# A change to a kernel

A Trainium2 kernel in Tile. Each change is traced through the code before it is run; then its result is given, and at the end why.

## The inputs

From the reference program:

~~~python
kernel_name = 'mk_seq_preln_d2_jaxref_r8_7569d6'
~~~

The reference program's inputs, by name, type and shape:

~~~text
L0_attn_x: float32 [4, 512, 256]
L0_attn_slope_rate: float32 [16, 1, 1]
L0_attn_W_qkvu: float32 [1024, 256]
L0_attn_W_out: float32 [256, 256]
L0_ffn_SU_ug: float32 [256]
L0_ffn_SU_dp: float32 [1024]
L0_ffn_Wscale_ug: float32 [2048]
L0_ffn_Wscale_dp: float32 [256]
L0_ffn_W_up: float32 [1024, 256]
L0_ffn_W_gate: float32 [1024, 256]
L0_ffn_W_down: float32 [256, 1024]
L1_attn_Wq: float32 [256, 256]
L1_attn_Wk: float32 [64, 256]
L1_attn_Wv: float32 [64, 256]
L1_attn_Wo: float32 [256, 256]
L1_ffn_ln_w: float32 [256]
L1_ffn_ff_ln_w: float32 [256]
L1_ffn_wq: float32 [256, 2048]
L1_ffn_wk: float32 [256, 512]
L1_ffn_wv: float32 [256, 512]
L1_ffn_wo: float32 [2048, 256]
L1_ffn_wg: float32 [256, 16]
L1_ffn_w1: float32 [16, 256, 256]
L1_ffn_w3: float32 [16, 256, 256]
L1_ffn_w2: float32 [16, 256, 256]
~~~

## The kernel

This version passes the check below. Parts that the changes do not touch are left out, as marked.

~~~python
from contextlib import ExitStack
import numpy as np
import concourse.bass as bass
import concourse.tile as tile
from concourse import mybir
from concourse._compat import with_exitstack
from concourse.masks import make_identity
F32 = mybir.dt.float32
AF = mybir.ActivationFunctionType
ALU = mybir.AluOpType
AX = mybir.AxisListType
P = 128
B = 4
S = 512
D = 256
NT = S // P
KC = D // P
EPS_LN = 1e-5
EPS_LIN = 1e-6
EPS_RMS = 1e-5
TOP_K = 4
NEXP = 16
C_COLS = {}
# ... lines 24 to 39 left out
C_N = _at
S_COLS = {}
# ... lines 42 to 51 left out
):
    S_COLS[_name] = slice(_at, _at + _n)
    _at += _n
S_N = _at
R_NAMES = ("q3", "kcos3", "ksin3", "qcos4", "qsin4", "kcos4", "ksin4")
@with_exitstack
def kernel_body(
    ctx: ExitStack,
    tc: tile.TileContext,
    x: bass.AP,
    consts: bass.AP,
    rope: bass.AP,
    small: bass.AP,
    w_qk: bass.AP,
    w_vu: bass.AP,
    w_lo: bass.AP,
    w_ug: bass.AP,
    w_dn: bass.AP,
    w_q3: bass.AP,
    w_kv3: bass.AP,
    w_o3: bass.AP,
    w_q4: bass.AP,
    w_k4: bass.AP,
    w_v4: bass.AP,
    w_o4: bass.AP,
    w_g: bass.AP,
    w_exp: bass.AP,
    out: bass.AP,
):
    nc = tc.nc
    xv = x.rearrange("b (t p) d -> (b t) p d", p=P)
    ov = out.rearrange("b (t p) d -> (b t) p d", p=P)
    cp = ctx.enter_context(tc.tile_pool(name="const", bufs=1))
    xp = ctx.enter_context(tc.tile_pool(name="resid", bufs=1))
    stat = ctx.enter_context(tc.tile_pool(name="stat", bufs=4))
    early = ExitStack()
    common = early.enter_context(tc.tile_pool(name="common", bufs=2, side="right"))
    pool_of = {}
    def open_psum(stack, name):
        pool_of["ps"] = stack.enter_context(
            tc.tile_pool(name=name, bufs=2, space=bass.MemoryType.PSUM)
        )
    open_psum(early, "ps")
    def psum2(name):
        return pool_of["ps"].tile([P, 2, 512], F32, tag="wide", bufs=2, name=name)
    def psum1(name):
        return pool_of["ps"].tile([P, 512], F32, tag="one", bufs=4, name=name)
    xt = [xp.tile([P, D], F32, tag=f"x{i}", name=f"x{i}") for i in range(B * NT)]
    cst = cp.tile([P, C_N], F32, tag="cst", name="cst")
    sml = cp.tile([P, S_N], F32, tag="sml", name="sml")
    for i in range(NT):
        nc.sync.dma_start(out=xt[i], in_=xv[i])
    nc.scalar.dma_start(out=cst, in_=consts)
    nc.scalar.dma_start(out=sml, in_=small)
    ident = cp.tile([P, P], F32, tag="ident", name="ident")
    make_identity(nc, ident)
    eps_ln = cp.tile([P, 1], F32, tag="eps_ln", name="eps_ln")
    nc.gpsimd.memset(eps_ln, EPS_LN)
    eps_lin = cp.tile([P, 1], F32, tag="eps_lin", name="eps_lin")
    nc.gpsimd.memset(eps_lin, EPS_LIN)
    eps_rms = cp.tile([P, 1], F32, tag="eps_rms", name="eps_rms")
    nc.gpsimd.memset(eps_rms, EPS_RMS)
    def C(name):
        return cst[:, C_COLS[name]]
    def SM(name):
        return sml[:, S_COLS[name]]
    w3 = ExitStack()
    wp3 = w3.enter_context(tc.tile_pool(name="w_a1", bufs=1, side="right"))
    wq3 = wp3.tile([P, KC, 512], F32, tag="wq3", name="wq3")
    wkv3 = wp3.tile([P, KC, 320], F32, tag="wkv3", name="wkv3")
    wo3 = wp3.tile([P, 4, D], F32, tag="wo3", name="wo3")
    rtab3 = wp3.tile([P, 3, S], F32, tag="rtab3", name="rtab3")
    tops = [wp3.tile([P, P], F32, tag=f"top{i}", name=f"top{i}") for i in range(2 * NT)]
    for top in tops:
        nc.gpsimd.memset(top, 0.0)
    latest = {}
    def transposed_pair(dst, col, srcs, scale=None):
        pt = psum1("pt").rearrange("p (c n) -> p c n", c=KC)
        for i, src in enumerate(srcs):
            for c in range(KC):
                nc.tensor.transpose(
                    pt[:, c, i * P : (i + 1) * P], src[:, c * P : (c + 1) * P], ident
                )
        if scale is None:
            nc.vector.tensor_copy(dst[:, :, col : col + 2 * P], pt)
        else:
            for c in range(KC):
                nc.vector.tensor_scalar_mul(
                    dst[:, c, col : col + 2 * P], pt[:, c, :], scale[:, c : c + 1]
                )
    def inv_root(var, eps, n, scale=1.0):
        root = stat.tile([P, n], F32, tag="root", name="root")
        latest["root"] = nc.scalar.activation(
            root, var, AF.Sqrt, bias=eps, scale=scale
        )
        inv = stat.tile([P, n], F32, tag="inv", name="inv")
        nc.vector.reciprocal(inv, root)
        return inv
    def layernorm(b, pool, tag, bufs):
        mv = stat.tile([P, NT, 2], F32, tag="mv", name="mv")
        for t in range(NT):
            st = stat.tile([P, 6], F32, tag="bn", name="bn")
            nc.vector.bn_stats(st, xt[b * NT + t])
            nc.vector.bn_aggr(mv[:, t, :], st)
        inv = inv_root(mv[:, :, 1], eps_ln, NT)
        tiles = []
        for t in range(NT):
            xn = pool.tile([P, D], F32, tag=tag, bufs=bufs, name=tag)
            nc.vector.tensor_scalar(
                xn, xt[b * NT + t], mv[:, t, 0:1], inv[:, t : t + 1],
                ALU.subtract, ALU.mult,
            )
            tiles.append(xn)
        return tiles
    def layernorm_T(b):
        tiles = layernorm(b, common, "xn", 6)
        xnT = common.tile([P, KC, S], F32, tag="xnT", name="xnT")
        for t in range(0, NT, 2):
            transposed_pair(xnT, t * P, tiles[t : t + 2])
        return xnT
    def project(dst, w, cols, srcT, tok):
        n = w.shape[1]
        for c in range(n):
            nc.tensor.matmul(
                dst, lhsT=w[:, c, cols], rhs=srcT[:, c, tok],
                start=(c == 0), stop=(c == n - 1),
            )
    def project_tok(dst, srcT, tok, w, cols, chunks=None):
        chunks = list(range(w.shape[1])) if chunks is None else chunks
        for i, c in enumerate(chunks):
            nc.tensor.matmul(
                dst, lhsT=srcT[:, i, tok], rhs=w[:, c, cols],
                start=(i == 0), stop=(i == len(chunks) - 1),
            )
    def tok(t):
        return slice(t * P, (t + 1) * P)
    with ExitStack() as l0:
        wp = l0.enter_context(tc.tile_pool(name="w_l0", bufs=1))
        wqk = wp.tile([P, KC, 512], F32, tag="wqk", name="wqk")
        wvu = wp.tile([P, KC, 512], F32, tag="wvu", name="wvu")
        wlo = wp.tile([P, KC, D], F32, tag="wlo", name="wlo")
        wug = [
            wp.tile([P, KC, 512], F32, tag=f"wug{n}", name=f"wug{n}") for n in range(4)
        ]
        wdn = wp.tile([P, 8, D], F32, tag="wdn", name="wdn")
        wtmp = wp.tile([P, 8, D], F32, tag="wtmp", name="wtmp")
# ... lines 198 to 209 left out
        with ExitStack() as a0:
            ap0 = a0.enter_context(tc.tile_pool(name="a0", bufs=2))
            tb = a0.enter_context(tc.tile_pool(name="a0_tab", bufs=1))
            nst = tb.tile([P, 16], F32, tag="nst", name="nst")
            nc.vector.tensor_scalar_mul(nst, SM("slope_tok"), -1.0)
            nsf = tb.tile([P, 2], F32, tag="nsf", name="nsf")
            nc.vector.tensor_scalar_mul(nsf, SM("slope_feat"), -1.0)
            decay = tb.tile([P, 4, 2, 2, P], F32, tag="decay", name="decay")
# ... lines 218 to 229 left out
            qdec = tb.tile([P, 2, P], F32, tag="qdec", name="qdec")
# ... lines 231 to 234 left out
            kdec = tb.tile([P, 16], F32, tag="kdec", name="kdec")
            nc.scalar.activation(kdec, nst, AF.Exp, scale=C("karr"))
            bdec = tb.tile([P, 2], F32, tag="bdec", name="bdec")
            nc.scalar.activation(bdec, nsf, AF.Exp, scale=float(P))
            for b in range(B):
                xnT = layernorm_T(b)
                qs = ap0.tile([P, 2, S], F32, tag="qs", name="qs")
                ks = ap0.tile([P, 2, S], F32, tag="ks", name="ks")
# ... lines 243 to 250 left out
                q2 = ap0.tile([P, 2, 2, S], F32, tag="q2", name="q2")
# ... lines 252 to 255 left out
                qd = ap0.tile([P, 2, S], F32, tag="qd", name="qd")
# ... lines 257 to 263 left out
                ouT = ap0.tile([P, KC, S], F32, tag="ouT", name="ouT")
                ssq = stat.tile([P, NT], F32, tag="ssq", name="ssq")
                state = None
                ous = []
                for t in range(NT):
                    pv = psum1("pv")
                    project_tok(pv, xnT, tok(t), wvu, slice(0, 512))
                    vu = ap0.tile([P, 512], F32, tag="vu", name="vu", bufs=3)
                    nc.scalar.copy(vu, pv)
                    sm = []
                    for half in range(2):
# ... lines 275 to 284 left out
                        s = ap0.tile([P, 2, 2, 2, P], F32, tag="sm", name="sm", bufs=4)
# ... lines 286 to 312 left out
                    if t < NT - 1:
# ... lines 314 to 318 left out
                        kd = ap0.tile([P, D], F32, tag="kd", name="kd")
# ... lines 320 to 333 left out
                        new = ap0.tile([P, 2, P], F32, tag="state", name="state", bufs=3)
# ... lines 335 to 345 left out
                    junk = common.tile([P, D], F32, tag="junk", name="junk")
# ... lines 347 to 349 left out
                    ou = ap0.tile([P, D], F32, tag="ou", name="ou", bufs=4)
# ... lines 351 to 362 left out
        with ExitStack() as f0:
            fp = f0.enter_context(tc.tile_pool(name="f0", bufs=2))
            su_ug = wp.tile([P, 2], F32, tag="su_ug", name="su_ug")
            nc.vector.tensor_scalar_mul(su_ug, SM("su_ug"), 1.0 / 16.0)
            su_dp = wp.tile([P, 8], F32, tag="su_dp", name="su_dp")
# ... lines 368 to 381 left out
            for h in (1, 2, 4):
# ... lines 383 to 386 left out
                for i, op in ((0, ALU.add), (1, ALU.subtract)):
                    for n in range(4 // h):
                        nc.gpsimd.tensor_tensor(
                            dv[:, n, i], sv[:, n, 0], sv[:, n, 1], op
                        )
                src, dst = dst, src
            wde = wp.tile([P, 8, D], F32, tag="wde", name="wde")
            for a in range(0, 8, 2):
                ph = psum1("phd").rearrange("p (i d) -> p i d", i=2)
                nc.tensor.matmul(
                    ph, lhsT=C("hpos"), rhs=src[:, a : a + 2, :], start=True, stop=True
                )
                for i in range(2):
# ... lines 400 to 404 left out
            for b in range(B):
                xnT = layernorm_T(b)
                hT = fp.tile([P, 8, S], F32, tag="hT", name="hT")
                for m in range(8):
                    pgu = psum2("pgu")
                    for i, col in ((0, 1024 + m * P), (1, m * P)):
                        project(
                            pgu[:, i, :], wug[col // 512],
                            slice(col % 512, col % 512 + P), xnT, slice(0, S),
                        )
                    g = fp.tile([P, S], F32, tag="g", name="g", bufs=3)
                    nc.scalar.activation(
                        g, pgu[:, 0, :], AF.Silu, scale=ws[:, 8 + m : 9 + m]
                    )
                    nc.vector.scalar_tensor_tensor(
# ... lines 420 to 422 left out
                for t in range(NT):
                    py = psum1("py")
                    project_tok(py[:, :D], hT, tok(t), wde, slice(0, D))
                    xi = xt[b * NT + t]
                    nc.vector.tensor_tensor(xi, py[:, :D], xi, ALU.add)
    wp1 = ctx.enter_context(tc.tile_pool(name="w_l1", bufs=1))
    rtab = wp1.tile([P, 4, S], F32, tag="rtab", name="rtab")
    nc.sync.dma_start(out=rtab, in_=rope[:, 3:, :])
    def R(name):
        i = R_NAMES.index(name)
        return rtab3[:, i, :] if i < 3 else rtab[:, i - 3, :]
    wq4 = wp1.tile([P, KC, 2048], F32, tag="wq4", name="wq4")
    wk4 = wp1.tile([P, KC, 512], F32, tag="wk4", name="wk4")
    wv4 = wp1.tile([P, KC, 512], F32, tag="wv4", name="wv4")
    wo4 = wp1.tile([P, 16, D], F32, tag="wo4", name="wo4")
    wg = wp1.tile([P, KC, NEXP], F32, tag="wg", name="wg")
    nc.sync.dma_start(out=wk4, in_=w_k4)
    nc.sync.dma_start(out=wv4, in_=w_v4)
    for c in range(KC):
        nc.sync.dma_start(out=wq4[:, c, :], in_=w_q4[:, c, :])
    nc.sync.dma_start(out=wo4, in_=w_o4)
    nc.sync.dma_start(out=wg, in_=w_g)
    h2 = wp1.tile([P, KC, B * S], F32, tag="h2", name="h2")
    mvs = wp1.tile([P, B * NT, 2], F32, tag="mvs", name="mvs")
    zinv = wp1.tile([P, B * NT], F32, tag="zinv", name="zinv")
    hinv = wp1.tile([P, B * NT], F32, tag="hinv", name="hinv")
    wt = wp1.tile([P, B * NT, NEXP], F32, tag="wt", name="wt")
    parity = [0]
    def next_tops():
        parity[0] ^= 1
        return tops[NT * parity[0] : NT * parity[0] + NT]
    def maxima_T(top, pool):
        pm = psum1("pm")
        for t in range(NT):
            nc.tensor.transpose(pm[:, tok(t)], top[t], ident)
        mT = pool.tile([P, S], F32, tag="mT", name="mT")
        nc.vector.tensor_copy(mT, pm)
        return mT
    def rows(g):
        return slice(32 * g, 32 * g + 32)
    with ExitStack() as a1:
        ap1 = a1.enter_context(tc.tile_pool(name="a1", bufs=2))
        v1s = []
        for i in range(2):
            v1 = ap1.tile([P, NT, 4, 32], F32, tag=f"v1_{i}", bufs=1, name=f"v1_{i}")
            nc.gpsimd.memset(v1, 1.0)
            v1s.append(v1)
        halves = [i + 16 if i < 16 else i for i in range(32)]
        for b in range(B):
            xnT = layernorm_T(b)
            qr = ap1.tile([P, 4, S], F32, tag="qr", name="qr")
            for j in range(4):
                pq = psum1("pq")
                project(pq, wq3, slice(j * P, (j + 1) * P), xnT, slice(0, S))
                nc.vector.tensor_tensor(qr[:, j, :], pq, R("q3"), ALU.mult)
            parts = []
            for i, name in ((0, "kcos3"), (1, "ksin3")):
                pk = psum1("pk3")
                project(pk, wkv3, slice(i * P, (i + 1) * P), xnT, slice(0, S))
                part = ap1.tile([P, S], F32, tag=f"kpart{i}", bufs=1, name=f"kpart{i}")
                nc.vector.tensor_tensor(part, pk, R(name), ALU.mult)
                parts.append(part)
            kr = ap1.tile([P, S], F32, tag="kr", name="kr")
            nc.gpsimd.tensor_tensor(kr, parts[0], parts[1], ALU.add)
            pv = psum1("pv3").rearrange("p (t n) -> p t n", t=NT)
            for t in range(NT):
                project_tok(pv[:, t, :64], xnT, tok(t), wkv3, slice(256, 320))
            v1 = v1s[b % 2]
            for g in range(4):
                nc.vector.tensor_copy(v1[:, :, g, :16], pv[:, :, g * 16 : (g + 1) * 16])
            top = next_tops()
            for t in range(NT):
                for j in range(4):
                    for half in range(2):
                        sc = psum2("sc")
                        for i in range(2):
                            g = 2 * half + i
                            nc.tensor.matmul(
                                sc[:, i, :], lhsT=qr[rows(g), j, tok(t)],
                                rhs=kr[rows(g), :], start=True, stop=True,
                            )
                        nc.vector.tensor_reduce(
                            top[t].rearrange("p (g n) -> p g n", n=32)[
                                :, 2 * half : 2 * half + 2, j
                            ],
                            sc, AX.X, ALU.max,
                        )
            mT = maxima_T(top, ap1)
            aoT = ap1.tile([P, 4, S], F32, tag="aoT", bufs=1, name="aoT")
            for j in range(4):
                oT = psum1("oT")
                for c in range(NT):
                    pTs = []
                    for half in range(2):
                        sT = psum2("sT")
                        for i in range(2):
                            g = 2 * half + i
                            nc.tensor.matmul(
                                sT[:, i, :], lhsT=kr[rows(g), tok(c)],
                                rhs=qr[rows(g), j, :], start=True, stop=False,
                            )
                        for i in range(2):
                            g = 2 * half + i
                            nc.tensor.matmul(
                                sT[:, i, :], lhsT=C("sel")[rows(g), j * P : (j + 1) * P],
                                rhs=mT[rows(g), :], start=False, stop=True,
                            )
                        pT = ap1.tile([P, 2, S], F32, tag="pT", name="pT", bufs=4)
                        nc.scalar.activation(pT, sT, AF.Exp)
                        pTs.append(pT)
                    for g in range(4):
                        nc.tensor.matmul(
                            oT[rows(g), :], lhsT=v1[:, c, g, :],
                            rhs=pTs[g // 2][:, g % 2, :],
                            start=(c == 0), stop=(c == NT - 1),
                        )
                sums = ap1.tile([P, S], F32, tag="sums", bufs=1, name="sums")
                nc.vector.stream_shuffle(sums, oT, halves)
                nc.vector.reciprocal(sums, sums)
                nc.vector.tensor_tensor(aoT[:, j, :], oT, sums, ALU.mult)
            for t in range(NT):
                py = psum1("py")
                project_tok(py[:, :D], aoT, tok(t), wo3, slice(0, D))
                xi = xt[b * NT + t]
                nc.vector.tensor_tensor(xi, py[:, :D], xi, ALU.add)
                st = stat.tile([P, 6], F32, tag="bn", name="bn")
                nc.vector.bn_stats(st, xi)
                nc.vector.bn_aggr(mvs[:, b * NT + t, :], st)
    inv = inv_root(mvs[:, :, 1], eps_ln, B * NT)
    nc.vector.tensor_copy(zinv, inv)
    msq = stat.tile([P, B * NT], F32, tag="msq", name="msq")
    nc.vector.tensor_tensor(msq, zinv, zinv, ALU.mult)
    nc.vector.tensor_tensor(msq, msq, mvs[:, :, 1], ALU.mult)
    inv = inv_root(msq, eps_rms, B * NT)
    nc.vector.tensor_tensor(hinv, inv, zinv, ALU.mult)
    w3.close()
    early.close()
    with ExitStack() as a2:
        a2.enter_context(tc.manual_schedule())
        with tc.issue_after(latest["root"].ins):
            nc.scalar.preload_act_table_set("natural_log_exp_and_others")
        ap2 = a2.enter_context(tc.tile_pool(name="a2", bufs=2))
        psu = a2.enter_context(
            tc.tile_pool(name="ps_a2", bufs=6, space=bass.MemoryType.PSUM)
        )
        def unit(name):
            return psu.tile([P, 512], F32, tag="u", bufs=6, name=name)
        NQ = 2 * B
        NS = 4 * NQ
        hTs, zs, krs, vss, qrs, lots, mTs, oTs, pvs, pend = ({} for _ in range(10))
        def norm_rows(b):
            hTs[b] = ap2.tile([P, KC, S], F32, tag="hT", bufs=2, name="hT")
            hn = []
            for t in range(NT):
                i = b * NT + t
                h = ap2.tile([P, D], F32, tag="hn", bufs=4, name="hn")
                nc.gpsimd.tensor_scalar(
                    h, xt[i], mvs[:, i, 0:1], hinv[:, i : i + 1],
                    ALU.subtract, ALU.mult,
                )
                hn.append(h)
            return hn
        def normed(b):
            zs[b] = ap2.tile([P, NT, D], F32, tag="z", bufs=2, name="z")
            for t in range(NT):
                i = b * NT + t
                nc.gpsimd.tensor_scalar(
                    zs[b][:, t, :], xt[i], mvs[:, i, 0:1], zinv[:, i : i + 1],
                    ALU.subtract, ALU.mult,
                )
        def turn(dst, col, srcs, scale):
            pt = unit("pt").rearrange("p (c n) -> p c n", c=KC)
            for i, src in enumerate(srcs):
                for c in range(KC):
                    nc.tensor.transpose(
                        pt[:, c, i * P : (i + 1) * P], src[:, c * P : (c + 1) * P], ident
                    )
            for c in range(KC):
                nc.vector.tensor_scalar_mul(
                    dst[:, c, col : col + 2 * P], pt[:, c, :], scale[:, c : c + 1]
                )
        def rope_part(w, base, i, hT, cos, sin):
            pr = unit("pr")
            project(pr, w, slice((base + i) * P, (base + i + 1) * P), hT, slice(0, S))
            parts = []
            for name in (cos, sin):
                part = ap2.tile([P, S], F32, tag=f"rope{i}{name[1:]}", bufs=1, name="rope")
                nc.vector.tensor_tensor(part, pr, R(name), ALU.mult)
                parts.append(part)
            return parts
        def rope_join(dst, lo, hi):
            nc.gpsimd.tensor_tensor(dst[:, 0, :], lo[0], hi[1], ALU.subtract)
            nc.gpsimd.tensor_tensor(dst[:, 1, :], hi[0], lo[1], ALU.add)
        def q_lo(s):
            q, j = divmod(s, 4)
            pend[s] = rope_part(
                wq4, 8 * (q % 2) + 2 * j, 0, hTs[q // 2], "qcos4", "qsin4"
            )
        def q_hi(s):
            q, j = divmod(s, 4)
            hi = rope_part(
                wq4, 8 * (q % 2) + 2 * j, 1, hTs[q // 2], "qcos4", "qsin4"
            )
            qr = ap2.tile([P, 2, S], F32, tag="qr4", bufs=6, name="qr4")
            rope_join(qr, pend.pop(s), hi)
            qrs[s] = qr
        def keys_lo(q):
            pend["k"] = rope_part(wk4, 2 * (q % 2), 0, hTs[q // 2], "kcos4", "ksin4")
        def keys_hi(q):
            hi = rope_part(wk4, 2 * (q % 2), 1, hTs[q // 2], "kcos4", "ksin4")
            kr = ap2.tile([P, 2, S], F32, tag="kr4", bufs=3, name="kr4")
            rope_join(kr, pend.pop("k"), hi)
            krs[q] = kr
        def values(q, half):
            if half == 0:
                vss[q] = ap2.tile([P, NT, 256], F32, tag="vs4", bufs=2, name="vs4")
            pv = unit("pv4").rearrange("p (t n) -> p t n", t=2)
            for i in range(2):
                project_tok(
                    pv[:, i, :], hTs[q // 2], tok(2 * half + i), wv4,
                    slice(256 * (q % 2), 256 * (q % 2) + 256),
                )
            nc.scalar.copy(vss[q][:, 2 * half : 2 * half + 2, :], pv)
        def out_proj(s, half):
            q, j = divmod(s, 4)
            py = unit("py4").rearrange("p (t n) -> p t n", t=2)
            for i in range(2):
                project_tok(
                    py[:, i, :], oTs[s], tok(2 * half + i), wo4, slice(0, D),
                    chunks=[8 * (q % 2) + 2 * j, 8 * (q % 2) + 2 * j + 1],
                )
            z = zs[q // 2][:, 2 * half : 2 * half + 2, :]
            nc.vector.tensor_tensor(z, py, z, ALU.add)
        def row_fill(s, ts):
            q, j = divmod(s, 4)
            if j == 0 and ts == (3,):
                for name in ("mx", "nm", "sm"):
                    lots[q, name] = ap2.tile(
# ... lines 661 to 678 left out
            for g in range(4):
                masked = ap2.tile([P, S], F32, tag="masked", bufs=4, name="masked")
# ... lines 681 to 692 left out
            return out
        def row_sums(s, parts):
            q, j = divmod(s, 4)
            for t, g, masked in parts:
                nc.scalar.activation(
                    masked, masked, AF.Exp, bias=lots[q, "nm"][:, t, g, j : j + 1],
                    accum_out=lots[q, "sm"][:, t, g, j : j + 1],
                )
        def row_logs(q):
            ls = stat.tile([P, NT, 4, 4], F32, tag="ls", bufs=2, name="ls")
            nc.scalar.activation(ls, lots[q, "sm"], AF.Ln)
            top = tops4[q % 2]
            nc.gpsimd.tensor_tensor(
                top.rearrange("p t (g n) -> p t g n", n=32)[:, :, :, :4],
                lots[q, "mx"], ls, ALU.add,
            )
        def logs_T(q):
            pm = unit("pm4")
            for t in range(NT):
                nc.tensor.transpose(pm[:, tok(t)], tops4[q % 2][:, t, :], ident)
            mT = ap2.tile([P, S], F32, tag="mT", bufs=1, name="mT")
            nc.vector.tensor_copy(mT, pm)
            mTs[q] = mT
# ... lines 716 to 737 left out
        def col_exp(fill):
            cs, us = fill
            pT = ap2.tile([P, 4, S], F32, tag="pT4", bufs=2, name="pT4")
# ... lines 741 to 743 left out
            for c in cs:
# ... lines 745 to 748 left out
                at += S - c * P
            return cs, pT
        def weigh(s, probs):
            q = s // 4
            cs, pT = probs
            if cs == (0,):
                pvs[s] = [
                    psu.tile([P, 512], F32, tag=f"po{k}", bufs=1, name="po4")
                    for k in range(2)
                ]
            for k in range(2):
                at = 0
                for c in cs:
                    n = S - c * P
                    for g in range(4):
                        nc.tensor.matmul(
                            pvs[s][k][rows(g), c * P :],
                            lhsT=vss[q][:, c, g * 64 + 32 * k : g * 64 + 32 * k + 32],
                            rhs=pT[:, g, at : at + n],
                            start=(c == 0), stop=(cs == (2,)),
                        )
                    at += n
        def weighed(s):
            oT = ap2.tile([P, 2, S], F32, tag="oT4", bufs=1, name="oT4")
            for k in range(2):
                nc.vector.tensor_copy(oT[:, k, :], pvs[s][k])
            del pvs[s]
            oTs[s] = oT
        def route(b):
            z = zs[b]
            st = {}
            def squares():
                ssq = stat.tile([P, NT], F32, tag="ssq", name="ssq")
                for t in range(NT):
                    junk = ap2.tile([P, D], F32, tag="hn", bufs=4, name="junk")
                    nc.scalar.activation(
                        junk, z[:, t, :], AF.Square, accum_out=ssq[:, t : t + 1]
                    )
                v = stat.tile([P, NT], F32, tag="rt_v", name="rt_v")
                nc.vector.tensor_scalar(
                    v, ssq, 1.0 / D, EPS_RMS, ALU.mult, ALU.add
                )
                y = stat.tile([P, NT], F32, tag="rt_y", name="rt_y")
                nc.scalar.activation(y, v, AF.Ln)
                nc.scalar.activation(y, y, AF.Exp, scale=-0.5)
                r = stat.tile([P, NT], F32, tag="rt_r", name="rt_r")
                nc.vector.tensor_tensor(r, y, y, ALU.mult)
                nc.vector.tensor_tensor(r, r, v, ALU.mult)
                nc.vector.tensor_scalar(r, r, -0.5, 1.5, ALU.mult, ALU.add)
                nc.vector.tensor_tensor(r, r, y, ALU.mult)
                st["inv"] = r
            def scale():
                st["hn"] = []
                for t in range(NT):
                    h = ap2.tile([P, D], F32, tag="hn", bufs=4, name="hn")
                    nc.gpsimd.tensor_scalar(
                        h, z[:, t, :], st["inv"][:, t : t + 1], None, ALU.mult
                    )
                    st["hn"].append(h)
            def turn_half(half):
                turn(
                    h2, b * S + 2 * half * P, st["hn"][2 * half : 2 * half + 2],
                    SM("ff_ln_w"),
                )
            def logits():
                pl = unit("pl").rearrange("p (t n) -> p t n", t=NT)
                for t in range(NT):
                    project_tok(
                        pl[:, t, :NEXP], h2, slice(b * S + t * P, b * S + (t + 1) * P),
                        wg, slice(0, NEXP),
                    )
                st["lg"] = ap2.tile([P, NT, NEXP], F32, tag="lg", bufs=1, name="lg")
                nc.vector.tensor_copy(st["lg"], pl[:, :, :NEXP])
                st["rank"] = ap2.tile([P, NT, NEXP], F32, tag="rank", bufs=1, name="rank")
            def residual():
                for t in range(NT):
                    xi = xt[b * NT + t]
                    nc.gpsimd.tensor_tensor(xi, xi, z[:, t, :], ALU.add)
            def ranks(half):
                ts = slice(2 * half, 2 * half + 2)
                shape = [P, 2, NEXP, NEXP]
                lg = st["lg"][:, ts, :]
                mine = lg.unsqueeze(3).to_broadcast(shape)
                other = lg.unsqueeze(2).to_broadcast(shape)
                above = ap2.tile(shape, F32, tag="above", bufs=1, name="above")
                nc.vector.tensor_tensor(above, other, mine, ALU.is_gt)
                same = ap2.tile(shape, F32, tag="same", bufs=1, name="same")
# ... lines 836 to 841 left out
                st["above"] = above
            def count(half):
                nc.vector.tensor_reduce(
                    st["rank"][:, 2 * half : 2 * half + 2, :], st["above"], AX.X, ALU.add
                )
            def gates():
                lg = st["lg"]
                sel = ap2.tile([P, NT, NEXP], F32, tag="selx", bufs=1, name="selx")
                nc.vector.tensor_scalar(sel, st["rank"], float(TOP_K), None, ALU.is_lt)
                mx = stat.tile([P, NT], F32, tag="mx", name="mx")
                nc.vector.tensor_reduce(mx, lg, AX.X, ALU.max)
                ex = ap2.tile([P, NT, NEXP], F32, tag="ex", bufs=1, name="ex")
# ... lines 854 to 858 left out
                den = stat.tile([P, NT], F32, tag="den", name="den")
                nc.vector.tensor_reduce(den, ex, AX.X, ALU.add)
                rden = stat.tile([P, NT], F32, tag="rden", name="rden")
# ... lines 862 to 872 left out
        for i in range(2):
            top = ap2.tile([P, NT, P], F32, tag=f"top4_{i}", bufs=1, name="top4")
# ... lines 875 to 877 left out
        def extra():
            if soon or later:
                (soon or later).pop(0)()
        def fresh(b):
            hn = []
            return [
                lambda: hn.extend(norm_rows(b)),
                lambda: turn(hTs[b], 0, hn[:2], SM("ln_w")),
                lambda: turn(hTs[b], 2 * P, hn[2:], SM("ln_w")),
            ]
        for piece in fresh(0):
# ... lines 889 to 891 left out
        last = None
# ... lines 893 to 951 left out
        for piece in route(B - 1):
            piece()
    with ExitStack() as m1:
        open_psum(m1, "ps_m1")
        ep = m1.enter_context(tc.tile_pool(name="m1", bufs=2))
        wep = m1.enter_context(tc.tile_pool(name="w_exp", bufs=2))
        for e in range(NEXP):
            we = wep.tile([P, 6, D], F32, tag="we", name="we")
            nc.sync.dma_start(out=we, in_=w_exp[e])
            for b in range(B):
# ... lines 962 to 965 left out
                g = ep.tile([P, 2, S], F32, tag="eg", name="eg")
# ... lines 967 to 970 left out
                aT = ep.tile([P, 2, S], F32, tag="aT", name="aT")
# ... lines 972 to 1025 left out
def _chunks(w):
    k, n = w.shape
    return np.ascontiguousarray(w.reshape(k // P, P, n).transpose(1, 0, 2))
def _cols(v):
    return np.asarray(v).reshape(-1, P).T
def _arrays(i):
# ... lines 1032 to 1051 left out
    half = np.where(row < 16, row, (row - 16 + 8) % 16)
    q3 = np.concatenate([(4 * grp + j) * 16 + half for j in range(4)])
# ... lines 1054 to 1076 left out
    wo3 = np.where(np.tile(row < 16, 4)[:, None], a["L1_attn_Wo"].T[o3], np.float32(0))
# ... lines 1078 to 1105 left out
def kernel(**inputs):
# ... lines 1107 to 1110 left out
    for name, a in _arrays(inputs).items():
        a = np.ascontiguousarray(a)
        arrays[f"in_{name}_dram"] = a
        args.append(
            nc.dram_tensor(
# ... lines 1116 to 1118 left out
    args.append(nc.dram_tensor("out_0_dram", (B, S, D), F32, kind="ExternalOutput").ap())
# ... lines 1120 to 1124 left out
~~~

## The check

Each version is built for the chip and then run in the instruction-level simulator with its race detector on. The run must end, and the outputs must be finite and agree with the reference within bounds. A version can fail by a data race, a semaphore race, a deadlock, NaN or inf, wrong values, a read of memory that it has not written, or a refusal by the build. The simulator fills memory that was never written with NaN and refuses most reads of bytes that still belong to an earlier tile. Tile gives a tile its slot at its first write; tiles of one tag take their slots in the order in which the code first writes them, while other ready work may be reordered; a deadlock over slots is found when the kernel is built. The race detector takes semaphore waits and drains, with what follows from them, as order. Queue order serves between TensorE's matmuls and transposes, except in the row-tile case below; on another engine it does not order a compute instruction's write after an earlier compute instruction's read, whatever the distance. It also counts as data races, when nothing orders them, two engines on one PSUM bank and 32-partition quadrant, reads included; two matmuls from different row tiles of one tiling mode into one bank and quadrant; and two Pool instructions in which different Q7 cores both read or both write the same 16 partitions, the cores being counted from each operand's start partition. A wait on an engine's compute instruction covers its earlier compute instructions. Most reads of SBUF or PSUM bytes last written under another tensor's name are refused, padding included.

## Change 1, to the kernel above

~~~diff
--- before.py
+++ after.py
@@ -85,13 +85,14 @@
     xp = ctx.enter_context(tc.tile_pool(name="resid", bufs=1))
     stat = ctx.enter_context(tc.tile_pool(name="stat", bufs=4))
     early = ExitStack()
-    common = early.enter_context(tc.tile_pool(name="common", bufs=2, side="right"))
+    common = early.enter_context(tc.tile_pool(name="common", bufs=2))
     pool_of = {}
     def open_psum(stack, name):
         pool_of["ps"] = stack.enter_context(
             tc.tile_pool(name=name, bufs=2, space=bass.MemoryType.PSUM)
         )
-    open_psum(early, "ps")
+    banks = ExitStack()
+    open_psum(banks, "ps")
     def psum2(name):
         return pool_of["ps"].tile([P, 2, 512], F32, tag="wide", bufs=2, name=name)
     def psum1(name):
@@ -121,6 +122,8 @@
     wkv3 = wp3.tile([P, KC, 320], F32, tag="wkv3", name="wkv3")
     wo3 = wp3.tile([P, 4, D], F32, tag="wo3", name="wo3")
     rtab3 = wp3.tile([P, 3, S], F32, tag="rtab3", name="rtab3")
+    amv = wp3.tile([P, B * NT, 2], F32, tag="amv", name="amv")
+    ainv = wp3.tile([P, B * NT], F32, tag="ainv", name="ainv")
     tops = [wp3.tile([P, P], F32, tag=f"top{i}", name=f"top{i}") for i in range(2 * NT)]
     for top in tops:
         nc.gpsimd.memset(top, 0.0)
@@ -147,6 +150,18 @@
         inv = stat.tile([P, n], F32, tag="inv", name="inv")
         nc.vector.reciprocal(inv, root)
         return inv
+    def inv_root_log(var, eps, n, scale=1.0):
+        v = stat.tile([P, n], F32, tag="rt_v", name="rt_v")
+        nc.vector.tensor_scalar(v, var, scale, eps, ALU.mult, ALU.add)
+        y = stat.tile([P, n], F32, tag="rt_y", name="rt_y")
+        nc.scalar.activation(y, v, AF.Ln)
+        nc.scalar.activation(y, y, AF.Exp, scale=-0.5)
+        r = stat.tile([P, n], F32, tag="rt_r", name="rt_r")
+        nc.vector.tensor_tensor(r, y, y, ALU.mult)
+        nc.vector.tensor_tensor(r, r, v, ALU.mult)
+        nc.vector.tensor_scalar(r, r, -0.5, 1.5, ALU.mult, ALU.add)
+        nc.vector.tensor_tensor(r, r, y, ALU.mult)
+        return r
     def layernorm(b, pool, tag, bufs):
         mv = stat.tile([P, NT, 2], F32, tag="mv", name="mv")
         for t in range(NT):
@@ -425,6 +440,12 @@
                     project_tok(py[:, :D], hT, tok(t), wde, slice(0, D))
                     xi = xt[b * NT + t]
                     nc.vector.tensor_tensor(xi, py[:, :D], xi, ALU.add)
+                    st = stat.tile([P, 6], F32, tag="bn", name="bn")
+                    nc.vector.bn_stats(st, xi)
+                    nc.vector.bn_aggr(amv[:, b * NT + t, :], st)
+                inv = inv_root(amv[:, b * NT : (b + 1) * NT, 1], eps_ln, NT)
+                nc.vector.tensor_copy(ainv[:, b * NT : (b + 1) * NT], inv)
+    early.close()
     wp1 = ctx.enter_context(tc.tile_pool(name="w_l1", bufs=1))
     rtab = wp1.tile([P, 4, S], F32, tag="rtab", name="rtab")
     nc.sync.dma_start(out=rtab, in_=rope[:, 3:, :])
@@ -447,120 +468,191 @@
     zinv = wp1.tile([P, B * NT], F32, tag="zinv", name="zinv")
     hinv = wp1.tile([P, B * NT], F32, tag="hinv", name="hinv")
     wt = wp1.tile([P, B * NT, NEXP], F32, tag="wt", name="wt")
-    parity = [0]
-    def next_tops():
-        parity[0] ^= 1
-        return tops[NT * parity[0] : NT * parity[0] + NT]
-    def maxima_T(top, pool):
-        pm = psum1("pm")
-        for t in range(NT):
-            nc.tensor.transpose(pm[:, tok(t)], top[t], ident)
-        mT = pool.tile([P, S], F32, tag="mT", name="mT")
-        nc.vector.tensor_copy(mT, pm)
-        return mT
     def rows(g):
         return slice(32 * g, 32 * g + 32)
+    banks.close()
     with ExitStack() as a1:
+        a1.enter_context(tc.manual_schedule())
+        with tc.issue_after(latest["root"].ins):
+            nc.scalar.preload_act_table_set("natural_log_exp_and_others")
         ap1 = a1.enter_context(tc.tile_pool(name="a1", bufs=2))
+        psa = a1.enter_context(
+            tc.tile_pool(name="ps_a1", bufs=7, space=bass.MemoryType.PSUM)
+        )
+        def unit1(name):
+            return psa.tile([P, 512], F32, tag="u", bufs=7, name=name)
         v1s = []
         for i in range(2):
             v1 = ap1.tile([P, NT, 4, 32], F32, tag=f"v1_{i}", bufs=1, name=f"v1_{i}")
             nc.gpsimd.memset(v1, 1.0)
             v1s.append(v1)
-        halves = [i + 16 if i < 16 else i for i in range(32)]
-        for b in range(B):
-            xnT = layernorm_T(b)
-            qr = ap1.tile([P, 4, S], F32, tag="qr", name="qr")
-            for j in range(4):
-                pq = psum1("pq")
-                project(pq, wq3, slice(j * P, (j + 1) * P), xnT, slice(0, S))
-                nc.vector.tensor_tensor(qr[:, j, :], pq, R("q3"), ALU.mult)
-            parts = []
-            for i, name in ((0, "kcos3"), (1, "ksin3")):
-                pk = psum1("pk3")
-                project(pk, wkv3, slice(i * P, (i + 1) * P), xnT, slice(0, S))
-                part = ap1.tile([P, S], F32, tag=f"kpart{i}", bufs=1, name=f"kpart{i}")
-                nc.vector.tensor_tensor(part, pk, R(name), ALU.mult)
-                parts.append(part)
-            kr = ap1.tile([P, S], F32, tag="kr", name="kr")
-            nc.gpsimd.tensor_tensor(kr, parts[0], parts[1], ALU.add)
-            pv = psum1("pv3").rearrange("p (t n) -> p t n", t=NT)
+        to_sums = [i + 16 if i < 16 else i for i in range(32)]
+        xnTs, qr1, kr1, mT1, ao1, pv1 = ({} for _ in range(6))
+        def rows_of(b):
+            tiles = []
             for t in range(NT):
-                project_tok(pv[:, t, :64], xnT, tok(t), wkv3, slice(256, 320))
-            v1 = v1s[b % 2]
+                i = b * NT + t
+                xn = ap1.tile([P, D], F32, tag="xn1", bufs=4, name="xn1")
+                nc.gpsimd.tensor_scalar(
+                    xn, xt[i], amv[:, i, 0:1], ainv[:, i : i + 1],
+                    ALU.subtract, ALU.mult,
+                )
+                tiles.append(xn)
+            xnTs[b] = ap1.tile([P, KC, S], F32, tag="xnT1", name="xnT1")
+            return tiles
+        def turn1(b, half, srcs):
+            pt = unit1("pt1").rearrange("p (c n) -> p c n", c=KC)
+            for i, src in enumerate(srcs):
+                for c in range(KC):
+                    nc.tensor.transpose(
+                        pt[:, c, i * P : (i + 1) * P], src[:, c * P : (c + 1) * P], ident
+                    )
+            nc.scalar.copy(xnTs[b][:, :, 2 * half * P : 2 * (half + 1) * P], pt)
+        def queries1(b, j):
+            pq = unit1("pq")
+            project(pq, wq3, slice(j * P, (j + 1) * P), xnTs[b], slice(0, S))
+            qr1[b, j] = ap1.tile([P, S], F32, tag="qr", bufs=7, name="qr")
+            nc.vector.tensor_tensor(qr1[b, j], pq, R("q3"), ALU.mult)
+        kparts = {}
+        def keys1(b, i):
+            pk = unit1("pk3")
+            project(pk, wkv3, slice(i * P, (i + 1) * P), xnTs[b], slice(0, S))
+            part = ap1.tile([P, S], F32, tag=f"kpart{i}", bufs=1, name=f"kpart{i}")
+            nc.vector.tensor_tensor(part, pk, R(("kcos3", "ksin3")[i]), ALU.mult)
+            kparts[i] = part
+            if i == 1:
+                kr1[b] = ap1.tile([P, S], F32, tag="kr", bufs=3, name="kr")
+                nc.gpsimd.tensor_tensor(kr1[b], kparts[0], kparts[1], ALU.add)
+        def values1(b):
+            pv = unit1("pv3").rearrange("p (t n) -> p t n", t=NT)
+            for t in range(NT):
+                project_tok(pv[:, t, :64], xnTs[b], tok(t), wkv3, slice(256, 320))
+            nc.scalar.copy(
+                v1s[b % 2][:, :, :, :16],
+                pv[:, :, :64].rearrange("p t (g d) -> p t g d", g=4),
+            )
+        def row_fill1(b, j, t):
+            top = tops[NT * (b % 2) + t]
             for g in range(4):
-                nc.vector.tensor_copy(v1[:, :, g, :16], pv[:, :, g * 16 : (g + 1) * 16])
-            top = next_tops()
+                sc = unit1("sc")
+                nc.tensor.matmul(
+                    sc, lhsT=qr1[b, j][rows(g), tok(t)], rhs=kr1[b][rows(g), :],
+                    start=True, stop=True,
+                )
+                nc.vector.tensor_reduce(
+                    top[:, 32 * g + j : 32 * g + j + 1], sc, AX.X, ALU.max
+                )
+        def maxima1(b):
+            pm = unit1("pm")
             for t in range(NT):
-                for j in range(4):
-                    for half in range(2):
-                        sc = psum2("sc")
-                        for i in range(2):
-                            g = 2 * half + i
-                            nc.tensor.matmul(
-                                sc[:, i, :], lhsT=qr[rows(g), j, tok(t)],
-                                rhs=kr[rows(g), :], start=True, stop=True,
-                            )
-                        nc.vector.tensor_reduce(
-                            top[t].rearrange("p (g n) -> p g n", n=32)[
-                                :, 2 * half : 2 * half + 2, j
-                            ],
-                            sc, AX.X, ALU.max,
-                        )
-            mT = maxima_T(top, ap1)
-            aoT = ap1.tile([P, 4, S], F32, tag="aoT", bufs=1, name="aoT")
-            for j in range(4):
-                oT = psum1("oT")
-                for c in range(NT):
-                    pTs = []
-                    for half in range(2):
-                        sT = psum2("sT")
-                        for i in range(2):
-                            g = 2 * half + i
-                            nc.tensor.matmul(
-                                sT[:, i, :], lhsT=kr[rows(g), tok(c)],
-                                rhs=qr[rows(g), j, :], start=True, stop=False,
-                            )
-                        for i in range(2):
-                            g = 2 * half + i
-                            nc.tensor.matmul(
-                                sT[:, i, :], lhsT=C("sel")[rows(g), j * P : (j + 1) * P],
-                                rhs=mT[rows(g), :], start=False, stop=True,
-                            )
-                        pT = ap1.tile([P, 2, S], F32, tag="pT", name="pT", bufs=4)
-                        nc.scalar.activation(pT, sT, AF.Exp)
-                        pTs.append(pT)
-                    for g in range(4):
-                        nc.tensor.matmul(
-                            oT[rows(g), :], lhsT=v1[:, c, g, :],
-                            rhs=pTs[g // 2][:, g % 2, :],
-                            start=(c == 0), stop=(c == NT - 1),
-                        )
-                sums = ap1.tile([P, S], F32, tag="sums", bufs=1, name="sums")
-                nc.vector.stream_shuffle(sums, oT, halves)
-                nc.vector.reciprocal(sums, sums)
-                nc.vector.tensor_tensor(aoT[:, j, :], oT, sums, ALU.mult)
-            for t in range(NT):
-                py = psum1("py")
-                project_tok(py[:, :D], aoT, tok(t), wo3, slice(0, D))
-                xi = xt[b * NT + t]
-                nc.vector.tensor_tensor(xi, py[:, :D], xi, ALU.add)
-                st = stat.tile([P, 6], F32, tag="bn", name="bn")
-                nc.vector.bn_stats(st, xi)
-                nc.vector.bn_aggr(mvs[:, b * NT + t, :], st)
-    inv = inv_root(mvs[:, :, 1], eps_ln, B * NT)
-    nc.vector.tensor_copy(zinv, inv)
-    msq = stat.tile([P, B * NT], F32, tag="msq", name="msq")
-    nc.vector.tensor_tensor(msq, zinv, zinv, ALU.mult)
-    nc.vector.tensor_tensor(msq, msq, mvs[:, :, 1], ALU.mult)
-    inv = inv_root(msq, eps_rms, B * NT)
-    nc.vector.tensor_tensor(hinv, inv, zinv, ALU.mult)
+                nc.tensor.transpose(pm[:, tok(t)], tops[NT * (b % 2) + t], ident)
+            mT1[b] = ap1.tile([P, S], F32, tag="mT", name="mT")
+            nc.vector.tensor_copy(mT1[b], pm)
+        def col_fill1(b, j, c):
+            us = [unit1("sT") for _ in range(4)]
+            for g in range(4):
+                nc.tensor.matmul(
+                    us[g], lhsT=kr1[b][rows(g), tok(c)], rhs=qr1[b, j][rows(g), :],
+                    start=True, stop=False,
+                )
+            for g in range(4):
+                nc.tensor.matmul(
+                    us[g], lhsT=C("sel")[rows(g), j * P : (j + 1) * P],
+                    rhs=mT1[b][rows(g), :], start=False, stop=True,
+                )
+            pT = ap1.tile([P, 4, S], F32, tag="pT", bufs=3, name="pT")
+            for g in range(4):
+                nc.scalar.activation(pT[:, g, :], us[g], AF.Exp)
+            return pT
+        def weigh1(b, j, c, pT):
+            if c == 0:
+                pv1[b, j] = psa.tile([P, 512], F32, tag="oT", bufs=1, name="oT")
+            for g in range(4):
+                nc.tensor.matmul(
+                    pv1[b, j][rows(g), :], lhsT=v1s[b % 2][:, c, g, :],
+                    rhs=pT[:, g, :], start=(c == 0), stop=(c == NT - 1),
+                )
+        def sums1(b, j):
+            if j == 0:
+                ao1[b] = ap1.tile([P, 4, S], F32, tag="aoT", name="aoT")
+            raw = ap1.tile([P, S], F32, tag="raw", name="raw")
+            nc.scalar.copy(raw, pv1.pop((b, j)))
+            sums = ap1.tile([P, S], F32, tag="sums", bufs=1, name="sums")
+            nc.vector.stream_shuffle(sums, raw, to_sums)
+            return raw, sums
+        def normalise1(b, j, raw, sums):
+            r = ap1.tile([P, S], F32, tag="r1", bufs=1, name="r1")
+            nc.scalar.activation(r, sums, AF.Ln)
+            nc.scalar.activation(r, r, AF.Exp, scale=-1.0)
+            nc.gpsimd.tensor_tensor(sums, sums, r, ALU.mult)
+            nc.gpsimd.tensor_scalar(sums, sums, -1.0, 2.0, ALU.mult, ALU.add)
+            nc.gpsimd.tensor_tensor(raw, raw, r, ALU.mult)
+            nc.gpsimd.tensor_tensor(ao1[b][:, j, :], raw, sums, ALU.mult)
+        def out_proj1(b, t):
+            py = unit1("py3")
+            project_tok(py[:, :D], ao1[b], tok(t), wo3, slice(0, D))
+            xi = xt[b * NT + t]
+            nc.vector.tensor_tensor(xi, py[:, :D], xi, ALU.add)
+            st = stat.tile([P, 6], F32, tag="bn", name="bn")
+            nc.vector.bn_stats(st, xi)
+            nc.vector.bn_aggr(mvs[:, b * NT + t, :], st)
+        def fresh1(b):
+            xn = []
+            return [
+                lambda: (xn.extend(rows_of(b)), turn1(b, 0, xn[:2])),
+                lambda: turn1(b, 1, xn[2:]),
+                lambda: keys1(b, 0),
+                lambda: keys1(b, 1),
+                lambda: queries1(b, 0),
+            ]
+        fill1 = []
+        def extra1():
+            if fill1:
+                fill1.pop(0)()
+        for piece in fresh1(0):
+            piece()
+        last = held = None
+        for s in range(-4, 4 * B + 1):
+            b, j = divmod(s, 4)
+            if j == 1 and b + 2 < B:
+                fill1.extend(fresh1(b + 2))
+            if j == 1 and b + 1 < B:
+                fill1.append(lambda b=b: values1(b + 1))
+            if j == 1 and 0 < b:
+                fill1.extend([lambda t=t, b=b: out_proj1(b - 1, t) for t in range(NT)])
+            for i in range(NT):
+                if b + 1 < B:
+                    row_fill1(b + 1, j, i)
+                if i == 0 and b + 1 < B and j < 3:
+                    queries1(b + 1, j + 1)
+                elif i == 0 and j == 0 and 0 <= b < B:
+                    maxima1(b)
+                else:
+                    extra1()
+                if i == 0 and j == 0 and 0 <= b < B and b + 1 < B:
+                    maxima1(b)
+                if held is not None and i == 1:
+                    normalise1(*held)
+                    held = None
+                pT = col_fill1(b, j, i) if 0 <= b < B else None
+                if last is not None:
+                    weigh1(*last)
+                    if last[2] == NT - 1:
+                        held = last[:2] + sums1(*last[:2])
+                last = (b, j, i, pT) if pT is not None else None
+        assert held is None
+        for t in range(NT):
+            out_proj1(B - 1, t)
+        inv = inv_root_log(mvs[:, :, 1], EPS_LN, B * NT)
+        nc.vector.tensor_copy(zinv, inv)
+        msq = stat.tile([P, B * NT], F32, tag="msq", name="msq")
+        nc.vector.tensor_tensor(msq, zinv, zinv, ALU.mult)
+        nc.vector.tensor_tensor(msq, msq, mvs[:, :, 1], ALU.mult)
+        inv = inv_root_log(msq, EPS_RMS, B * NT)
+        nc.vector.tensor_tensor(hinv, inv, zinv, ALU.mult)
     w3.close()
-    early.close()
     with ExitStack() as a2:
         a2.enter_context(tc.manual_schedule())
-        with tc.issue_after(latest["root"].ins):
-            nc.scalar.preload_act_table_set("natural_log_exp_and_others")
         ap2 = a2.enter_context(tc.tile_pool(name="a2", bufs=2))
         psu = a2.enter_context(
             tc.tile_pool(name="ps_a2", bufs=6, space=bass.MemoryType.PSUM)
@@ -784,19 +876,7 @@
                     nc.scalar.activation(
                         junk, z[:, t, :], AF.Square, accum_out=ssq[:, t : t + 1]
                     )
-                v = stat.tile([P, NT], F32, tag="rt_v", name="rt_v")
-                nc.vector.tensor_scalar(
-                    v, ssq, 1.0 / D, EPS_RMS, ALU.mult, ALU.add
-                )
-                y = stat.tile([P, NT], F32, tag="rt_y", name="rt_y")
-                nc.scalar.activation(y, v, AF.Ln)
-                nc.scalar.activation(y, y, AF.Exp, scale=-0.5)
-                r = stat.tile([P, NT], F32, tag="rt_r", name="rt_r")
-                nc.vector.tensor_tensor(r, y, y, ALU.mult)
-                nc.vector.tensor_tensor(r, r, v, ALU.mult)
-                nc.vector.tensor_scalar(r, r, -0.5, 1.5, ALU.mult, ALU.add)
-                nc.vector.tensor_tensor(r, r, y, ALU.mult)
-                st["inv"] = r
+                st["inv"] = inv_root_log(ssq, EPS_RMS, NT, scale=1.0 / D)
             def scale():
                 st["hn"] = []
                 for t in range(NT):
~~~

### Trace

1. The diff in order.
   - `common` loses `side="right"`. The first PSUM pool moves to its own stack `banks`.
   - `amv` and `ainv` (128 B and 64 B) join `w_a1`. `inv_root_log` is added in `stat`, with tags rt_v, rt_y and rt_r.
   - The f0 tail gains bn statistics, an `inv_root` and a copy to `ainv`. `early.close()` moves before `w_l1`.
   - `next_tops` and `maxima_T` go. `banks.close()` precedes a1.
   - a1 becomes a manual schedule: PSUM `u` x7 and `oT` x1; SBUF xn1 x4, xnT1 x2, qr x7, kr x3, mT x2, pT x3, aoT x2, raw x2, sums, r1.
   - The final roots use Ln/Exp. The preload leaves a2. `route` calls `inv_root_log`.

2. Pool nesting. The left stack is const, resid, stat, common, then w_l0 with a0 or f0. l0 exits before `early.close()`, so common is on top when it closes and `w_l1` opens afterwards. The right side holds only w_a1, closed by `w3.close()` after a1. In PSUM, `banks.close()` precedes ps_a1, which leaves before ps_a2. No call to `layernorm_T`, `psum1` or `psum2` is printed between those closes and `open_psum(m1, ...)`. The nesting is last-in-first-out.

3. PSUM count: `u` is [P, 512] F32, one bank, x7; `oT` adds one. Eight banks exactly, as the chip has.

4. SBUF in bytes. a1 is v1 4096, xn1 4096, xnT1 8192, qr 14336, kparts 4096, kr 6144, mT 4096, pT 24576, aoT 16384, raw 4096, sums 2048, r1 2048 = 94208. w_a1 is 4096+2560+4096+6144+4096+192 = 21184. w_l1 is about 66960 and resid 16384. That makes 198736 before const and stat, leaving about 14,100 of about 212,800. The passing a2, from its printed tags (hT 8192, hn 4096, z 8192, rope 8192, qr4 24576, kr4 12288, vs4 8192, lots 1536, masked 8192, mT 2048, pT4 16384, oT4 4096, top4 4096, route tiles about 5120), reaches about 115200; with w_l1 and resid, 198544. The two peaks differ by about 200 B; stat grows by about 384 B as rt_* go from 16 to 64 B. C_N and S_N are left out, so the absolute sum cannot be formed. The nearness to a phase that fits is evidence, leaving a small open risk.

5. The f0 tail. Is `amv` complete before use? `bn_aggr(amv[:, b * NT + t, :], st)` covers indices 0 to 15, and `ainv` gets four columns per b. `rows_of(b)` reads `amv[:, i, 0:1]` and `ainv[:, i : i + 1]` for exactly these. The bn, root and inv tags now make layernorm(b+1) take slots after FFN(b). FFN(b) needs nothing from b+1, so no cycle arises; overlap may shrink.

6. Driver, first trips. `fresh1(0)` gives xnT, kr and qr(0,0). s=-4: row_fill1(0,0,0), then queries (0,1). s=-3 queues fresh1(1) and values1(0); i=0 gives queries (0,2), and three pieces follow. s=-2: queries (0,3), then keys1(1,1), queries (1,0), values1(0). s=-1 finds the list empty. At s=0 kr(1), qr(1,0), v1 and the four maxima columns of batch 0 exist; `maxima1(0)` runs at i=0 before `col_fill1(0,0,0)`. Every producer stands ahead.

7. A middle trip, s=5 (b=1, j=1): five fresh pieces, values1(2), four out_proj1(0), ten in all. Room is 3 at s=5, 3 at s=6, 4 at s=7: ten. keys1(3,1) is piece 4, at s=6 i=1, and queries (3,0) piece 5, at s=6 i=2; row_fill1(3,0,...) starts at s=8. The list is drained just in time.

8. Can qr with seven slots block itself under a fixed order? The eighth tile is (1,3) at s=2 and needs (0,0), last read by col_fill1(0,0,3) at s=0. The ninth, (2,0), at s=2 i=2, needs (0,1), done at s=1. The eleventh, (2,2), at s=5 needs (0,3), done at s=3. The thirteenth, (3,0), at s=6 needs (1,1), done at s=5. Each release precedes its claim.

9. Other slots. kr(3) at s=6 takes kr(0), last read at s=3. xnT1 of batch 3 at s=5 takes batch 1's, last read by values1(1) at s=2 i=3. pT has at most two live of three. aoT of batch 2 is written at s=9, after out_proj1(0) at s=7. `oT` is copied by `nc.scalar.copy(raw, pv1.pop((b, j)))` at i=0; the next `weigh1` with c=0 comes at i=1. No claim precedes its release in code order.

10. Aliasing across batches. v1s[0] is rewritten by values1(2) at s=6, while weigh1(0,3,3) is at s=4 i=0. tops of batch 2 are written from s=4 and maxima1(0) read them at s=0. Row fills at s=4b write the other parity from the one maxima1(b) transposes. The uncovered top columns still hold `nc.gpsimd.memset(top, 0.0)`.

11. PE row tiles. Each `sc` and each `us[g]` owns a bank, and both matmuls into `us[g]` use rows(g), so no two row tiles meet in a bank undivided. A bank changes row tile only after its DVE or ACT reader, which waited on the earlier matmul. `weigh1` contracts all 128 partitions; its g differ by column tile and quadrant. The PSUM page of the Trainium skill makes such groups in different quadrants independent, so each start clears only its own. `project_tok` groups in pv3 and py3 complete one after another.

12. Operands. Pool works on raw, sums, r1, xt, amv and ainv, all SBUF. PSUM readers are ACT and DVE, F32. `values1` reads only the 64 written columns per t. `stream_shuffle` reads `raw`, fully written. Pointer scalars are [P, 1] F32.

13. Arithmetic. r = exp(-ln s); raw*r*(2 - s*r) is one Newton step for 1/s. `to_sums` maps rows 0-15 to 16-31, the all-ones columns of v1. s lies near 1 to 512, so Ln is safe. `inv_root_log` gives y(1.5 - 0.5 v y²), the former route code; `scale=1.0 / D` preserves it, and eps arrives as a float to an immediate. The activation page has exp and ln in one set.

14. The preload follows the last root, that of f0 b=3. That root needs statistics built on all batch 3 Silu results, so those ACT instructions lie before it.

15. Last trip, s=16: weigh1(3,3,3) at i=0 sets `held`, i=1 normalises, `last` is None and the assertion holds. out_proj1(2) was emptied by s=14. Then out_proj1(3,t) fills mvs 12 to 15 before the roots read all sixteen.

16. Weighing. No fault was followed to a failure. The riskiest new access is the reuse of the single `oT` bank, closed by the copy to `raw` standing before the next c=0 weigh. The remaining doubt is the SBUF total with its unseen constants, then builder behaviour around the manual schedule. The forecast is a pass.

Verdict before the run: it passes the check (chance of passing: 80 in 100).

### Result

The version passed the check. It also gave the right result on a Trainium2 chip.

## Why change 1 passed

A near version deadlocked:

~~~text
DeadlockException: Deadlock detected!
Tile qr_2846 (needed by I-2847, InstTensorTensor from kernel.py::515) is waiting for a slot of tag 'qr' (without tag= or offset=, a tile's tag is its name) of pool 'a1' (bufs=6); all of that tag's slots are held by qr_2237, qr_2316, qr_2352, qr_2439, qr_2580, qr_2756.
Tile sT_2893 (needed by I-2897, InstMatmult from kernel.py::554) is waiting for a slot of tag 'u' of pool 'ps_a1' (bufs=7); all of that tag's slots are held by pq_2843, sT_2891, sT_2892, sc_2869, sc_2872, sc_2875, sc_2878.
If the tiles on a line above must be live at the same time, raise bufs= for their tag or give some of them another tag.
[cut]
~~~

From that version to this one:

~~~diff
--- before.py
+++ after.py
@@ -512,5 +512,5 @@
             pq = unit1("pq")
             project(pq, wq3, slice(j * P, (j + 1) * P), xnTs[b], slice(0, S))
-            qr1[b, j] = ap1.tile([P, S], F32, tag="qr", bufs=6, name="qr")
+            qr1[b, j] = ap1.tile([P, S], F32, tag="qr", bufs=7, name="qr")
             nc.vector.tensor_tensor(qr1[b, j], pq, R("q3"), ALU.mult)
         kparts = {}
~~~

The likeliest break is a slot cycle under `a1.enter_context(tc.manual_schedule())`. The call `queries1(2, 0)` is the fifth piece of `fresh1(2)`, queued at s=1, and runs at s=2, i=2. The qr tiles still to be read are then (0,2), (0,3) and (1,0) to (1,3), six in all. Tile (0,2) has its last readers in `col_fill1(0, 2, 3)`, one inner step later, at s=2, i=3. The new tile is the seventh, and `bufs=7` gives it the slot of (0,1), last read at s=1.

With `bufs=6` it would need the slot of (0,2). The near version's message fits this. Tile `qr_2846`, needed by the multiply I-2847, waits on six held slots. Its source `pq_2843` keeps a bank, and the four `sc` tiles also keep theirs, likely because their reductions follow that multiply on the Vector queue. With `sT_2891` and `sT_2892` all seven `u` slots are taken, so `sT_2893` waits. Those sT tiles likely belong to `col_fill1(0, 2, 3)`, which alone could free the slot of (0,2). The message prints no batch indices, so that mapping comes from the code.

The deciding rule comes from the code and the message: a slot's last reader must not depend on the claim that reuses the slot, or on work held up behind that claim on its engine. In later batches the same spacing holds; (3,0) at s=6 takes the slot of (1,1), read last at s=5.

The trace in hindsight. The forecast was right. Step 8 decided it: its ninth tile, (2,0) at s=2, i=2, reusing (0,1), is exactly the claim that fails with six slots. It did not say that the margin is zero, and step 16 ranked the single `oT` bank as the riskiest access instead. Step 7's schedule supports the count: ten pieces, with room for 3, 3 and 4. No step about order or slots is false. Step 4's growth of stat counts only the rt_* tags: the printed `inv_root` calls with `B * NT` columns are gone, so the root and inv slots may shrink, and about 384 B is not shown to be the net growth. The pass settles the open SBUF total of step 4, which rested on the left-out C_N and S_N, and the builder's handling of the manual schedule. The separate chip run gave the right result as well.

To carry over. When a software-pipelined loop is put under a manual schedule, count the tiles of each tag still awaiting a reader at each new claim, including claims made by queued filler pieces, and compare the peak with `bufs`.
